# A change to a kernel

A Trainium2 kernel in raw Bass. Each change is traced through the code before it is run; then its result is given, and at the end why.

## The inputs

From the reference program:

~~~python
kernel_name = 'mk_macaron_d1_jaxref_r8_57dfd8'
~~~

The reference program's inputs, by name, type and shape:

~~~text
L0_attn_hidden_states: float32 [4, 1024, 128]
L0_attn_Wq: float32 [128, 128]
L0_attn_bq: float32 [128]
L0_attn_Wk: float32 [128, 128]
L0_attn_bk: float32 [128]
L0_attn_Wv: float32 [128, 128]
L0_attn_bv: float32 [128]
L0_attn_Wo: float32 [128, 128]
L0_attn_bo: float32 [128]
L0_ffn_gate_w: float32 [8, 128]
L0_ffn_w_gate: float32 [8, 512, 128]
L0_ffn_w_up: float32 [8, 512, 128]
L0_ffn_w_down: float32 [8, 128, 512]
~~~

## The kernel

This version passes the check below. Parts that the changes do not touch are left out, as marked.

~~~python
import numpy as np
import concourse.bass as bass
from concourse import mybir
from concourse.alu_op_type import AluOpType as ALU
from contextlib import ExitStack
F32 = mybir.dt.float32
BF16 = mybir.dt.bfloat16
I32 = mybir.dt.int32
ACT = mybir.ActivationFunctionType
AX = mybir.AxisListType
B, N, D = 4, 1024, 128
E, I = 8, 512
CAP = N // E * 2
H, HD = 16, 8
P = 128
CH = N // P
T = B * CH
# ... lines 18 to 21 left out
ROWS_H = HB * E
# ... lines 23 to 25 left out
NQ = B * G
# ... lines 27 to 72 left out
def program(nc, t, x1, out, zd, qk, vp, md, ud, dd, rd):
    ctx = ExitStack()
    with ctx:
# ... lines 76 to 100 left out
        ones = sb("ones", [P, P], F32)
# ... lines 102 to 112 left out
        affT = ZT[:, 0:N]
        aff = ZT[:, N:2 * N].rearrange("p (c j r) -> p c j r", c=CH, j=8)
        affc = sb("affc", [P, CH, ROWS_H], F32)
        affE = sb("affE", [P, P], F32)
        ge = sb("ge", [P, N], BF16)
# ... lines 118 to 138 left out
        half = sb("half", [P, CH, ROWS_H], F32)
# ... lines 140 to 151 left out
        cos = sb("cos", [P, N], F32)
        sin = sb("sin", [P, N], F32)
# ... lines 154 to 163 left out
        parts = sb("parts", [P, 2, 3, N], BF16)
        pair = sb("pair", [P, CH, 256], F32)
        Kst = [sb(f"Kst{i}", [P, 2, N], BF16) for i in range(2)]
        Qst = [sb(f"Qst{i}", [P, 2, N], BF16) for i in range(2)]
# ... lines 168 to 172 left out
        U = [sb(f"U{i}", [P, N], F32) for i in range(3)]
# ... lines 174 to 179 left out
        scr = sb("scr", [P, 4, N], F32)
        num, den = scr[:, 0:2, :], scr[:, 2:4, :]
        room = onehot[:, :, :, :].rearrange("p b c s -> p (b c s)").bitcast(F32).rearrange("p (i n) -> p i n", i=2)
        pairs = {4: (scr[:, 0, :], scr[:, 2, :]), 5: (scr[:, 1, :], scr[:, 3, :]), 6: (room[:, 0, :], room[:, 1, :]),
# ... lines 184 to 206 left out
        s_x = [sem(f"x{b}") for b in range(B)]
# ... lines 208 to 249 left out
        s_scat = [sem(f"scat{b}") for b in range(B)]
# ... lines 251 to 258 left out
        s_roped = sem("roped")
        s_hi = sem("hi")
        s_rest = sem("rest")
        s_mid = sem("mid")
        s_parts = sem("parts")
        s_partst = [sem(f"partst{i}") for i in range(2)]
# ... lines 265 to 275 left out
        s_S = sem("S")
        s_exp = sem("exp")
        s_pv = sem("pv")
        s_U = sem("U")
# ... lines 280 to 291 left out
        s_out = [sem(f"out{b}") for b in range(B)]
# ... lines 293 to 304 left out
        def tiles(i):
            return slice(i % B * CH, (i % B + 1) * CH)
        def nth(i):
            return i + 1 if i < 2 * B else i - 2
        def turned(i):
            b, g = i % B, 2 * (i % 2) + 1
            if i in (2 * B, 2 * B + 1):
                return s_lsub, b + 1
            if i // B == 1:
                return (s_side, side["s", 1 + g] + 1) if b < 2 else (s_win, win["T", g] + 1)
            return written(("f", i // 2 if i < B else i // 2 - 2, g))
# ... lines 316 to 324 left out
        def _(sp):
# ... lines 326 to 338 left out
            def store_z(i):
                sp.wait_ge(s_zlo, i + 1)
                sp.wait_ge(s_zhi, i + 1)
                sp.dma_start(zd_out[i % B], Z[:, i % 2 * CH:(i % 2 + 1) * CH, :]).then_inc(s_zst, 16)
# ... lines 343 to 358 left out
            for h in range(2):
                sp.dma_start(x1[h], t["x"][h * HB * N:(h + 1) * HB * N, :]).then_inc(s_copy, 16)
# ... lines 361 to 366 left out
            def store_parts(u):
                b, op = u // 2, u % 2
                sp.wait_ge(s_parts, u + 1)
                for g in range(G):
                    for r in range(2):
                        sp.dma_start(qk[op, b * G + g, r].rearrange("k p n -> p k n"),
                                     parts[32 * g + 16 * r:32 * g + 16 * r + 16, u % 2, :, :]).then_inc(s_partst[u % 2], 16)
# ... lines 374 to 380 left out
            def load(q):
                k = q % 3
                if q == 0:
                    sp.wait_ge(s_partst[0], 128)
                    sp.wait_ge(s_partst[1], 128)
                    sp.wait_ge(s_vst, 16)
                    sp.wait_ge(s_rows, 6)
                if q == 2:
                    sp.wait_ge(s_vst, 16 * B)
                    sp.wait_ge(s_rows, 8)
                if q == G:
                    for i in range(2):
                        sp.wait_ge(s_partst[i], 128 * B)
# ... lines 394 to 401 left out
            def maxima(q):
                k = q % 3
                sp.wait_ge(s_mT, q + 1)
                sp.dma_start(md, mT[:, :]).then_inc(s_md, 16)
                sp.wait_ge(s_md, 16 * q + 16)
                for r in range(2):
                    sp.dma_start(Qst[k][64 * r + 48:64 * r + ROWS, :, :],
                                 md.rearrange("(j r t c) n -> r t j (c n)", j=2, r=2, t=3)[r]).then_inc(s_mrow[k], 16)
# ... lines 410 to 425 left out
            def store_inverse(b):
                sp.wait_ge(s_inv, b + 1)
                rows = 16 if b < B - 1 else 12
                sp.dma_start(rd[b % 2, 0:rows].rearrange("r (s n) -> (r s) n", n=P), dens[0:8 * rows, :]).then_inc(s_rd, 16)
            def load_inverse(b):
                sp.wait_ge(s_rd, 16 * b + 16)
                for r in range(16 if b < B - 1 else 12):
                    sp.dma_start(den[8 * r:8 * r + 8, b % 2, :], rd[b % 2, r].partition_broadcast(8)).then_inc(s_den[b % 2], 16)
            def last_group(half):
                cols = slice(half * 512, (half + 1) * 512)
                sp.wait_ge(s_U, 2 * NQ + half)
                for h in range(4):
                    sp.dma_start(tail[half][4 * h:4 * h + 4, :],
                                 U[(NQ - 1) % 3][32 * h + 8:32 * h + 9, cols]).then_inc(s_tail, 16)
                for h in range(4):
                    sp.dma_start(num[96 + 8 * h:104 + 8 * h, 1, cols], U[(NQ - 1) % 3][32 * h:32 * h + 8, cols]).then_inc(s_tailnum[half], 16)
            tail_rows = dd[NQ - 1].rearrange("h n -> (h n)").rearrange("(i r n) -> i r n", i=2, n=P)
            def store_tail(half):
                sp.wait_ge(s_tailinv, half + 1)
                sp.dma_start(tail_rows[half], tail[half][:, :]).then_inc(s_taild, 16)
            def load_tail(half):
                cols = slice(half * 512, (half + 1) * 512)
                sp.wait_ge(s_taild, 16 * half + 16)
                for h in range(4):
                    sp.dma_start(den[96 + 8 * h:104 + 8 * h, 1, cols],
                                 tail_rows[half].rearrange("r n -> (r n)")[512 * h:512 * h + 512].partition_broadcast(8)
                                 ).then_inc(s_tailden[half], 16)
# ... lines 453 to 471 left out
            for b in range(2, B):
# ... lines 473 to 477 left out
            maxima(0)
# ... lines 479 to 482 left out
            maxima(1)
            for q in range(1, NQ):
# ... lines 485 to 492 left out
                if q == 3:
                    sp.wait_ge(s_roped, 8)
# ... lines 495 to 498 left out
                if q + 1 < NQ:
                    maxima(q + 1)
# ... lines 501 to 508 left out
            load_results(B - 1)
            last_group(0)
            store_inverse(B - 1)
            store_tail(0)
            load_inverse(B - 1)
            load_tail(0)
            last_group(1)
            store_tail(1)
            load_tail(1)
            write_out(2)
            write_out(3)
            load_weights(18)
            store_z(10)
            store_z(11)
            for j in range(19, NIT):
                load_weights(j)
        @block.gpsimd
        def _(pool):
            GP = nc.gpsimd
            GP.memset(ones[:, :], 1.0).then_inc(s_fill, 1)
            GP.memset(halves[:, :, :], 0.5).then_inc(s_fill, 1)
            rows = [(vst, 1.0), (onesm[:, :, :], 1.0)]
            for i in range(2):
                rows += [(Kst[i][64 * r + 32:64 * r + 64, :, :], -1.0) for r in range(2)]
            for n, (a, value) in enumerate(rows):
                GP.memset(a, value).then_inc(s_rows, 1)
                pool.wait_ge(s_rows, n + 1)
            def gather(j):
                p = j % 2
                if j % E == 0:
                    pool.wait_ge(s_zst, 32 * (j // E + 1))
                pool.wait_ge(s_idx, j + 1)
                if j >= 2:
                    pool.wait_ge(s_xtr, j - 1)
                pool.sem_inc(s_held, 1)
                for k in range(HB * SH):
                    pool.indirect_dma_start(
                        xg[p][:, k, :], None, zd[j // E % 2], bass.IndirectOffsetOnAxis(idx[j % 6][:, k:k + 1], 0)
                    ).then_inc(s_gath[p], 16)
            def scatter(j):
                acc = x1[j // E] if j < RUN else out
                rows = idxo if j >= NIT - E else idx
                if j == 0:
                    pool.wait_ge(s_copy, 32)
                for k in range(HB * SH):
                    b = batches(j)[k // SH]
                    if k % SH == 0:
                        if j >= RUN and j % E == 0:
                            pool.wait_ge(s_out[b], 16)
                        if adds_before(j):
                            pool.wait_ge(s_scat[b], adds_before(j))
                    if j % RUN == RUN - 1:
                        pool.wait_ge(*((s_scaled, 3 * (j // RUN) + k + 1) if k < 3 else (s_ye, j + 1)))
                    elif k == 0:
                        pool.wait_ge(s_ye, j + 1)
                    pool.sem_inc(s_held, 1)
                    pool.indirect_dma_start(
                        acc, bass.IndirectOffsetOnAxis(rows[j % 6][:, k:k + 1], 0),
                        ye[j % 2][:, k, :], None, compute_op=ALU.add
                    ).then_inc(s_scat[batches(j)[k // SH]], 16)
            def gains(hh):
                v = vals[hh % 2][:, :, :, :].rearrange("p t e k -> p (t e) k")
                flat = lambda a: a[:, :, :].rearrange("p c r -> p (c r)")
                pool.wait_ge(s_const, 16 * 8)
                pool.wait_ge(s_affc, hh + 1)
                if hh >= 2:
                    pool.wait_ge(s_comp, E * (hh - 1))
                n = 6 * hh
                GP.tensor_tensor(half[:, :, :], affc[:, :, :], halves[:, :, :], ALU.mult).then_inc(s_vals, 1)
                pool.wait_ge(s_vals, n + 1)
                GP.tensor_copy(v[:, :, 2], flat(half)).then_inc(s_vals, 1)
                pool.wait_ge(s_vals, n + 2)
                GP.tensor_tensor(flat(res[0]), flat(half), v[:, :, 2], ALU.subtract).then_inc(s_vals, 1)
                pool.wait_ge(s_vals, n + 3)
                GP.tensor_copy(v[:, :, 3], flat(res[0])).then_inc(s_vals, 1)
                pool.wait_ge(s_vals, n + 4)
                GP.tensor_tensor(flat(res[1]), flat(res[0]), v[:, :, 3], ALU.subtract).then_inc(s_vals, 1)
                pool.wait_ge(s_vals, n + 5)
                GP.tensor_copy(v[:, :, 4], flat(res[1])).then_inc(s_vals, 1)
            def rest(u):
                a, b = pairs.get(u, (scr[:, u % 2, :], scr[:, 2 + u % 2, :]))
                pool.wait_ge(s_hi, u + 1)
                GP.tensor_tensor(b, a, parts[:, u % 2, 0, :], ALU.subtract).then_inc(s_rest, 1)
            def lowest(u):
# ... lines 593 to 598 stand in the diff
                GP.tensor_tensor(a, a, (cos, sin)[i][:, :], ALU.mult).then_inc(s_mul, 1)
            def add_products(u):
                a, b = pairs[u]
                pool.wait_ge(s_mul, 2 * (u - 3))
                GP.tensor_tensor(a, a, b, ALU.add).then_inc(s_roped, 1)
            def maxima(q):
                pool.wait_ge(s_mx, q + 1)
                pool.wait_ge(s_mt, q + 1)
                GP.tensor_tensor(mparts[:, :, 0, :], mx[:, :, :], onesm[:, :, :], ALU.mult).then_inc(s_pool, 1)
                pool.wait_ge(s_pool, 3 * q + 1)
                GP.tensor_tensor(mres[:, :, :], mx[:, :, :], mparts[:, :, 0, :], ALU.subtract).then_inc(s_pool, 1)
                pool.wait_ge(s_pool, 3 * q + 2)
                GP.tensor_tensor(mparts[:, :, 1, :], mres[:, :, :], onesm[:, :, :], ALU.mult).then_inc(s_pool, 1)
                pool.wait_ge(s_pool, 3 * q + 3)
                GP.tensor_tensor(mparts[:, :, 2, :], mres[:, :, :], mparts[:, :, 1, :], ALU.subtract).then_inc(s_mp, 1)
            def add_bias(b):
                pool.wait_ge(s_zhi, B + b + 1)
                for n in range(b * CH, (b + 1) * CH):
                    last = GP.tensor_tensor(X[:, n, :], X[:, n, :], bo[:, :], ALU.add)
                last.then_inc(s_xb, 1)
            chain = [0]
            def link(ins):
                chain[0] += 1
                ins.then_inc(s_gp, 1)
                pool.wait_ge(s_gp, chain[0])
            def fold(result, a):
                width = a.shape[-1]
                while width > 2:
                    width //= 2
                    low, high = a[..., 0:width], a[..., width:2 * width]
                    link(GP.tensor_tensor(low, low, high, ALU.add))
                link(GP.tensor_tensor(result, a[..., 0], a[..., 1], ALU.add))
            def normalise_sums(i):
                b = i % B
                x, z = X[:, tiles(i), :], Z[:, i % 2 * CH:(i % 2 + 1) * CH, :]
                wide = lambda a: a[:, :].unsqueeze(2).to_broadcast([P, CH, D])
                pool.wait_ge(*was_read(("p", b, 1)))
                pool.wait_ge(*turned(i - 2))
                pool.wait_ge(s_zst, 64 if i < 10 else 96)
                pool.wait_ge(s_parts, 8)
                link(GP.tensor_tensor(terms[:, :, 0:D // 2], x[:, :, 0:D // 2], x[:, :, D // 2:D], ALU.add))
                fold(xsum[:, :], terms[:, :, 0:D // 2])
                link(GP.tensor_scalar(xmean[:, :], xsum[:, :], 1.0 / D, None, ALU.mult))
                link(GP.tensor_tensor(z, x, wide(xmean), ALU.subtract))
                link(GP.tensor_tensor(terms, z, z, ALU.mult))
                fold(xsum[:, :], terms)
                link(GP.tensor_scalar(xvar[:, :], xsum[:, :], 1.0 / D, EPS, ALU.mult, ALU.add))
            def normalise_rows(i):
                z = Z[:, i % 2 * CH:(i % 2 + 1) * CH, :]
                link(GP.tensor_scalar(guess[:, :].bitcast(I32), xvar[:, :].bitcast(I32), -0.5, 1597463007.0, ALU.mult, ALU.add))
                for n in range(4):
                    link(GP.tensor_tensor(error[:, :], guess[:, :], guess[:, :], ALU.mult))
                    link(GP.tensor_tensor(error[:, :], error[:, :], xvar[:, :], ALU.mult))
                    link(GP.tensor_scalar(error[:, :], error[:, :], -0.5, 1.5, ALU.mult, ALU.add))
                    link(GP.tensor_tensor(guess[:, :], guess[:, :], error[:, :], ALU.mult))
                for part, sem in ((slice(0, 4), s_zlo), (slice(4, 8), s_zhi)):
                    GP.tensor_tensor(z[:, part, :], z[:, part, :], guess[:, part].unsqueeze(2).to_broadcast([P, 4, D]),
                                     ALU.mult).then_inc(sem, 1)
                    pool.wait_ge(sem, i + 1)
            def normalise(i):
                normalise_sums(i)
                normalise_rows(i)
            def logits(b, experts):
                z = Z[:, b * CH:(b + 1) * CH, :]
                pool.wait_ge(s_gate_rows, 16)
                for e in experts:
                    for i in range(2):
                        last = GP.tensor_tensor(both[:, i, :, :], z, gate_rows[:, e + i, :].unsqueeze(1).to_broadcast([P, CH, D]),
                                                ALU.mult)
                    link(last)
                    fold(scores[:, b, e:e + 2, :], both)
            def below_largest(b):
                ts = slice(b * CH, (b + 1) * CH)
                by_token = scores[:, b, :, :].rearrange("p e t -> p t e")
                pool.wait_ge(s_lmax, 1)
                GP.tensor_tensor(lsub[:, ts, :], by_token, lmax[:, ts].unsqueeze(2).to_broadcast([P, CH, E]),
                                 ALU.subtract).then_inc(s_lsub, 1)
            def affinities():
                pool.wait_ge(s_lexp, 3)
                link(GP.tensor_tensor(lsub[:, :, 0:E // 2], lexp[:, :, 0:E // 2], lexp[:, :, E // 2:E], ALU.add))
                fold(lsum[:, :], lsub[:, :, 0:E // 2])
                pool.sem_inc(s_lsum, 1)
                pool.wait_ge(s_lrec, 1)
                for b in range(HB):
                    ts = slice(b * CH, (b + 1) * CH)
                    last = GP.tensor_tensor(aff[:, :, :, b * E:(b + 1) * E],
                                            lexp[:, ts, :].unsqueeze(2).to_broadcast([P, CH, 8, E]),
                                            lrec[:, ts].unsqueeze(2).unsqueeze(3).to_broadcast([P, CH, 8, E]), ALU.mult)
                last.then_inc(s_aff, 1)
                for b in range(HB):
                    ts = slice(b * CH, (b + 1) * CH)
                    last = GP.tensor_tensor(affc[:, :, b * E:(b + 1) * E], lexp[:, ts, :],
                                            lrec[:, ts].unsqueeze(2).to_broadcast([P, CH, E]), ALU.mult)
                last.then_inc(s_affc, 1)
            pool.wait_ge(s_fill, 2)
            gains(0)
            gather(0)
            gather(1)
            pool.wait_ge(s_aconst, 16 * 10)
            GP.tensor_tensor(bvb[:, :], ones[:, :], bvc[:, 0:1].to_broadcast([P, D]), ALU.mult).then_inc(s_bvb, 1)
            for it in range(RUN):
                if it + 2 < RUN:
                    gather(it + 2)
                if it:
                    scatter(it - 1)
                if it == 2:
                    gains(1)
            scatter(RUN - 1)
            rest(2)
            rest(3)
            lowest(2)
            lowest(3)
            product(4, 0)
            product(4, 1)
            add_products(4)
            product(5, 0)
            maxima(0)
            product(5, 1)
            add_products(5)
            rest(4)
            product(6, 0)
            product(6, 1)
            lowest(4)
            add_products(6)
            pool.wait_ge(s_vst, 16 * B)
            pool.wait_ge(s_roped, 7)
            for r in range(2):
                GP.memset(Kst[2][64 * r + 32:64 * r + 64, :, :], -1.0).then_inc(s_rows, 1)
                pool.wait_ge(s_rows, 7 + r)
# ... lines 728 to 736 stand in the diff
                pool.wait_ge(s_den[b % 2], 256 * (b // 2 + 1))
                GP.tensor_tensor(num[:, b % 2, :], num[:, b % 2, :], den[:, b % 2, :], ALU.mult).then_inc(s_ctx, 1)
# ... lines 739 to 749 stand in the diff
                    normalise(8)
                if q == 9:
                    logits(0, (0, 2))
                if q == 10:
                    logits(0, (4, 6))
                if q == 11:
                    normalise(9)
                if q == 12:
                    logits(1, (0, 2))
                if q == 13:
                    logits(1, (4, 6))
                    pool.sem_inc(s_logits, 1)
                    below_largest(0)
                    below_largest(1)
                if q == 14:
                    affinities()
                    gains(2)
            gather(RUN)
            gather(RUN + 1)
            for it in range(RUN, NIT):
                if it == RUN:
                    normalise_sums(10)
                if it + 2 < NIT:
                    gather(it + 2)
                if it == RUN:
                    normalise_rows(10)
                if it > RUN:
                    scatter(it - 1)
                if it == 19:
                    gains(3)
            scatter(NIT - 1)
            for b in range(B):
                pool.wait_ge(s_scat[b], 512)
        @block.scalar
        def _(act):
            S = nc.scalar
            def deviation(i):
                act.wait_ge(s_ve, nth(i))
                S.activation(sd[:, tiles(i)], veps[:, tiles(i)], ACT.Sqrt).then_inc(s_sd, 1)
            def normalise(i, first=0, end=CH):
                act.wait_ge(s_shift, nth(i))
                if i >= 2 and not first:
                    act.wait_ge(*turned(i - 2))
                    if i in (2, 3, 4, 5, 10, 11):
                        act.wait_ge(s_zst, 32 * min(i // 2, 3))
                for n in range(first, end):
                    r = i % B * CH + n
                    last = S.activation(Z[:, i % 2 * CH + n, :], X[:, r, :], ACT.Identity, bias=shift[:, r:r + 1], scale=rstd[:, r:r + 1])
                    if n == CH // 2 - 1:
                        last.then_inc(s_zlo, 1)
                if end == CH:
                    last.then_inc(s_zhi, 1)
            def front(hh, n):
                key = ("f", hh, n)
                if n < 4:
                    act.wait_ge(*written(key))
                    S.activation(ZT[:, n * 512:(n + 1) * 512], bank_of_use(key), ACT.Copy).then_inc(s_room, 1)
                elif n == 4:
                    act.wait_ge(*((s_lsub, 2) if hh == 2 else was_read(key)))
                    S.activation(lexp[:, :, :], lsub[:, :, :], ACT.Exp).then_inc(s_lexp, 1)
                elif n < 7:
                    act.wait_ge(*written(key))
                    S.activation(affT[:, (n - 5) * 512:(n - 4) * 512], bank_of_use(key), ACT.Copy).then_inc(s_room, 1)
            def values_out(u, bank):
                if u % 2 == 0 and u >= 2:
                    act.wait_ge(s_vst, 16 * (u // 2))
                if u == 0:
                    act.wait_ge(s_rows, 1)
                for g in range(G):
                    last = S.activation(vst[:, g, 4 * (u % 2):4 * (u % 2) + 4, :, 0:8],
                                        bank.rearrange("p (k g h d) -> p g k h d", k=4, g=4, h=4)[:, g], ACT.Copy)
                return last
            def high(u):
                act.wait_ge(s_roped, u + 1)
                if u >= 2:
                    act.wait_ge(s_partst[u % 2], 128 * (u // 2))
                S.activation(parts[:, u % 2, 0, :], pairs[u][0] if u in pairs else scr[:, u % 2, :], ACT.Copy).then_inc(s_hi, 1)
            def middle(u):
                act.wait_ge(s_rest, u + 1)
                S.activation(parts[:, u % 2, 1, :], pairs[u][1] if u in pairs else scr[:, 2 + u % 2, :], ACT.Copy).then_inc(s_mid, 1)
            def setup(m):
# ... lines 831 to 834 left out
                elif m >= 5 and (m - 5) % 5 == 4:
# ... lines 836 to 838 left out
                    high(u)
            def between(it, k):
# ... lines 841 to 867 left out
                if (it, k) == (13, 1):
                    middle(0)
                if (it, k) == (14, 1):
                    middle(1)
# ... lines 872 to 898 left out
                    if u == 0:
                        between(it, 0)
                    if u == 1:
                        between(it, 1)
                        if it - 1 in SEARCH:
                            outputs(it - 1)
                        between(it, 2)
                    if u == 2:
                        if not last:
                            turn_tokens(it + 1)
                        between(it, 3)
                between(it, 4)
            deviation(0)
            normalise(0, 4)
            front(0, 0)
            front(0, 1)
            deviation(1)
            normalise(1, 4)
            for n in range(2, 8):
                front(0, n)
            act.wait_ge(s_lexp, 1)
            S.activation(warm[:, :], sd[:, 0:8], ACT.Silu)
            turn_tokens(0)
            for it in range(RUN):
                expert(it)
            middle(2)
            middle(3)
            def window_use(key):
                act.wait_ge(s_win, win[key] + 1)
                return pS[:, win[key] % 3, :]
            def turned_half(g):
                S.activation(ZT[:, g * 512:(g + 1) * 512], window_use(("T", g)), ACT.Copy).then_inc(s_winr, 1)
            def projected(u, i):
                if u < 6 and i == 0:
                    act.wait_ge(s_rest, u - 1)
                if u < 6 and i == 2:
                    act.wait_ge(s_parts, u - 1)
                if u == 6 and i == 0:
                    act.wait_ge(s_comp, RUN)
                bias = (bq, br)[i // 2]
                S.activation(pairs[u][i // 2][:, i % 2 * 512:(i % 2 + 1) * 512], window_use(("PR", u, i)), ACT.Identity,
                             bias=bias[:, u % 2:u % 2 + 1]).then_inc(s_winr, 1)
            def value_rows(u):
                act.wait_ge(s_v, u - 3)
                values_out(u, pO[:, :]).then_inc(s_vs, 1)
            deviation(6)
            deviation(7)
            act.wait_ge(s_sd, 8)
            S.activation(warm[:, :], sd[:, 0:8], ACT.Exp)
            normalise(6)
            turned_half(0)
            turned_half(1)
            normalise(7)
            for i in range(4):
                projected(4, i)
            value_rows(4)
            turned_half(2)
            turned_half(3)
            for i in range(4):
                projected(5, i)
            value_rows(5)
            for i in range(4):
                projected(6, i)
            value_rows(6)
            high(4)
            act.wait_ge(s_win, win["m",] + 1)
            act.nop().then_inc(s_mt, 1)
            S.activation(mT[:, :], pS[0:96, win["m",] % 3, 0:64].bitcast(BF16), ACT.Copy).then_inc(s_mT, 1)
            act.wait_ge(s_mT, 1)
            act.nop().then_inc(s_winr, 1)
            for i in range(4):
                projected(7, i)
            value_rows(7)
            high(5)
            middle(4)
            act.nop().then_inc(s_exp, 2)
            for k in range(3):
                act.nop().then_inc(s_ust[k], 16)
            act.nop().then_inc(s_U, 1)
            def result(q, half):
# ... lines 979 to 984 stand in the diff
                for s in range(16):
                    for j in range(2):
                        act.wait_ge(s_S, 32 * q + 2 * s + j + 1)
                        act.wait_ge(s_pv, 16 * q + s + 1)
                        for r in range(2):
                            S.activation(Pt[:, s % 4, j, r * 512:(r + 1) * 512], pS[:, bank_of(k, 4 * s + 2 * j + r), :], ACT.Exp,
                                         scale=SCALE).then_inc(s_exp, 1)
                        if j and s == 1 and q:
                            result(q - 1, 1)
                        if j and s == 9:
                            result(q, 0)
                        if 4 * s + 2 * j + 2 == TURN and q + 1 < NQ:
# ... lines 997 to 1012 stand in the diff
                group(q)
            act.wait_ge(s_pv, 16 * NQ + 1)
            turn_tokens(RUN)
            result(NQ - 1, 1)
            act.wait_ge(s_sd, 8)
            S.activation(warm[:, :], sd[:, 0:8], ACT.Silu)
            for it in range(RUN, NIT):
                expert(it)
        @block.tensor
        def _(pe):
            M = nc.tensor
            done = [0]
            def open_bank(key):
                if key in ring:
                    pe.wait_ge(s_Ar, ring[key] + 1)
                else:
                    assert side[key] == done[0], key
                    done[0] += 1
                    if side[key] >= 7:
                        pe.wait_ge(s_room, side[key])
                return bank_of_use(key), written(key)[0]
            def front(hh, n):
                bank, sem = open_bank(("f", hh, n))
                i = 2 * hh + (n // 2 if n < 4 else 0) + (4 if hh >= 2 else 0)
                if n < 4:
                    pe.wait_ge((s_zlo, s_zhi)[n % 2], i + 1)
                    for k in range(4):
                        last = M.transpose(bank[:, k * P:(k + 1) * P], Z[:, 4 * n + k, :], ident[:, :])
                elif n == 4:
                    if hh:
                        pe.wait_ge(*was_read(("f", hh, 3)))
                    for k in range(0 if hh else CH, HT):
                        if hh == 0 and k % 4 == 0:
                            pe.wait_ge(*was_read(("f", 0, k // 4)))
                        last = M.matmul(bank[:, k * E:(k + 1) * E], ZT[:, k * P:(k + 1) * P], gate_t[:, :], start=True, stop=True)
                elif n < 7:
                    if n == 5:
                        pe.wait_ge(s_aff, hh + 1)
                    for k in range(4):
                        last = M.transpose(bank[:, k * P:(k + 1) * P], aff[:, 4 * (n - 5) + k, :, :].rearrange("p j r -> p (j r)"),
                                           ident[:, :])
                elif n == 7:
                    pe.wait_ge(s_affc, hh + 1)
                    for k in range(4):
                        last = M.matmul(bank[32 * k:32 * k + 32, 0:P], affc[:, 2 * k:2 * k + 2, :].rearrange("p c r -> p (c r)"), ident[:, :],
                                        start=True, stop=True, tile_position=(0, 32 * k))
                elif n < 8 + ROUNDS:
                    pe.wait_ge(s_cnt, (ROUNDS + 2) * hh + n - 7)
                    last = M.matmul(bank[:, 0:1], same_try[:, :], passed[:, :], start=True, stop=True)
                elif n == 8 + ROUNDS:
                    pe.wait_ge(s_cnt, (ROUNDS + 2) * hh + ROUNDS + 1)
                    M.matmul(bank[:, 0:1], same_row[:, :], cgt[:, :], start=True, stop=True)
                    last = M.matmul(bank[:, 1:2], earlier[:, :], ceq[:, :], start=True, stop=True)
                elif n == 9 + ROUNDS:
                    pe.wait_ge(s_cnt, (ROUNDS + 2) * hh + ROUNDS + 2)
                    last = M.matmul(bank[:, 0:1], earlier[:, :], csel[:, :], start=True, stop=True)
                else:
                    pe.wait_ge(s_slotp, hh + 1)
                    last = M.matmul(bank[:, 0:P], slotp[:, :], identb[:, :], start=True, stop=True)
                last.then_inc(sem, 1)
            def project(op, w, a, bank):
                return M.matmul(bank, w[:, op, :], ZT[:, a * 512:(a + 1) * 512], start=True, stop=True)
            def project_values(u, bank):
                b, op = u // 2, u % 2
                for k in range(4):
                    c = b % 2 * CH + 4 * op + k
                    last = M.matmul(bank[:, k * D:(k + 1) * D], ZT[:, c * P:(c + 1) * P], wv[:, :], start=True, stop=True)
                return last
            def setup(m):
                bank, sem = open_bank(("s", m))
                if m == 0:
                    pe.wait_ge(s_aconst, 16 * 10)
                    pe.wait_ge(s_bvb, 1)
                    for op in range(2):
                        M.matmul(bank[:, op * D:(op + 1) * D], wqT[:, op, :], turn[:, :], start=True, stop=True)
                    M.matmul(bank[:, 256:258], turn[:, :], bq[:, :], start=True, stop=True)
                    last = M.matmul(bank[:, 384:512], bvb[:, :], wo[:, :], start=True, stop=True)
                elif m < 5:
                    pe.wait_ge((s_zhi, s_zlo)[m % 2], 4 + (m - 1) // 2 + 1)
                    for k in range(4):
# ... lines 1093 to 1196 left out
            def warm_up(count):
                for n in range(count):
                    M.matmul(pY[:, 0:P], ones[:, :], ones[:, :], start=True, stop=True)
# ... lines 1200 to 1219 left out
            def piece(q, a):
                k, j, c, half = q % 3, a // 16, (a // 2) % 8, a % 2
                pe.wait_ge(s_Ar, ring[q, a] + 1)
                for r in range(2):
                    last = M.matmul(pA[ring[q, a] % 2][:, r, :], Qst[k][64 * r:64 * r + 48, j, c * P:(c + 1) * P],
                                    Kst[k][64 * r:64 * r + 48, j, half * 512:(half + 1) * 512], start=True, stop=True)
# ... lines 1226 to 1334 left out
        def _(dve):
# ... lines 1336 to 1343 left out
            def moments(i):
                if i == 0:
                    dve.wait_ge(s_first, 16)
                elif i < B:
                    dve.wait_ge(s_x[i], 16)
                elif i < 2 * B:
                    dve.wait_ge(s_x[i % B], 32)
                else:
                    dve.wait_ge(*was_read(("p", i % B, 1)))
                ts = range(i % B * CH, (i % B + 1) * CH)
# ... lines 1354 to 1362 left out
            def scale_and_shift(i):
                dve.wait_ge(s_sd, nth(i))
                link(V.reciprocal(rstd[:, tiles(i)], sd[:, tiles(i)]))
                V.scalar_tensor_tensor(shift[:, tiles(i)], mv[:, tiles(i), 0], -1.0, rstd[:, tiles(i)], ALU.mult, ALU.mult).then_inc(s_shift, 1)
# ... lines 1367 to 1375 left out
            def front(hh, n):
# ... lines 1377 to 1385 left out
                if n == 4:
                    logits = bank[:, 0:HT * E].rearrange("p (t e) -> p t e", e=E)
                    link(V.reduce_max(lmax[:, :], logits, AX.X))
                    V.tensor_tensor(lsub[:, :, :], logits, lmax[:, :].unsqueeze(2).to_broadcast([P, HT, E]),
# ... lines 1390 to 1396 left out
                elif n < 8 + ROUNDS:
                    r = n - 8
                    V.tensor_scalar(step[:, :], bank[:, 0:1], float(1 << (3 * (ROUNDS - 1 - r))), None, ALU.mult).then_inc(signal_read(key), 1)
# ... lines 1400 to 1408 left out
                elif n == 8 + ROUNDS:
                    V.tensor_scalar(need[:, :], bank[:, 0:1], -1.0, float(CAP), ALU.mult, ALU.add)
                    V.tensor_copy(eqoff[:, :], bank[:, 1:2]).then_inc(signal_read(key), 1)
                    dve.wait_ge(*was_read(key))
                    link(V.tensor_tensor_scan(eqrank[:, :], ones[:, :], eq[:, :], eqoff[:, :], ALU.mult, ALU.add))
                    link(V.scalar_tensor_tensor(seleq[:, :], eqrank[:, :], need[:, :], eq[:, :], ALU.is_le, ALU.mult))
                    V.scalar_tensor_tensor(sel[:, :], gt[:, :], 1.0, seleq[:, :], ALU.mult, ALU.add,
                                           accum_out=csel[:, :]).then_inc(s_cnt, 1)
                elif n == 9 + ROUNDS:
                    V.tensor_copy(seloff[:, :], bank[:, 0:1]).then_inc(signal_read(key), 1)
                    dve.wait_ge(*was_read(key))
                    link(V.tensor_tensor_scan(rank[:, :], ones[:, :], sel[:, :], seloff[:, :], ALU.mult, ALU.add))
                    V.tensor_tensor(slotp[:, :], rank[:, :], sel[:, :], ALU.mult).then_inc(s_slotp, 1)
# ... lines 1422 to 1425 left out
            def affinities(hh):
# ... lines 1427 to 1430 left out
                for b in range(HB):
                    ts = slice(b * CH, (b + 1) * CH)
                    last = V.tensor_tensor(aff[:, :, :, b * E:(b + 1) * E],
                                           lexp[:, ts, :].unsqueeze(2).to_broadcast([P, CH, 8, E]),
                                           lrec[:, ts].unsqueeze(2).unsqueeze(3).to_broadcast([P, CH, 8, E]), ALU.mult)
                last.then_inc(s_aff, 1)
                for b in range(HB):
                    ts = slice(b * CH, (b + 1) * CH)
                    last = V.tensor_tensor(affc[:, :, b * E:(b + 1) * E], lexp[:, ts, :],
                                           lrec[:, ts].unsqueeze(2).to_broadcast([P, CH, E]), ALU.mult)
# ... lines 1441 to 1448 left out
            def pick(j):
# ... lines 1450 to 1459 left out
                if j >= NIT - E:
                    V.tensor_scalar(idxo[r][:, :], row[:, :], float(HB * N), None, ALU.add)
            def outputs(j):
# ... lines 1463 to 1466 left out
                for k in range(HB * SH):
                    last = V.tensor_scalar(ye[j % 2][:, k, :], pY[:, k * D:(k + 1) * D], gain[j % 6][:, k:k + 1], None, ALU.mult)
                last.then_inc(s_ye, 1)
            def last_outputs(j):
                for b in batches(j - 2):
                    dve.wait_ge(s_scat[b], adds_before(j - 2) + 32)
                for k in range(HB * SH):
                    dve.wait_ge(*((s_part, 3 * (j // RUN) + k + 1) if k < 3 else (s_down, j + 1)))
                    V.tensor_scalar(ye[j % 2][:, k, :], last_bank[k][:, 0:D], gain[j % 6][:, k:k + 1], None,
                                    ALU.mult).then_inc(s_scaled if k < 3 else s_ye, 1)
            def hidden(it, u):
# ... lines 1478 to 1482 left out
                V.tensor_tensor(hid[it % 2][:, u, :], sg[:, u % 2, :], pU[u % 2], ALU.mult).then_inc(s_hid, 1)
            def setup(m):
# ... lines 1485 to 1498 left out
                if i == 0 and u >= 2:
                    dve.wait_ge(s_rest, u - 1)
                if i == 2 and u >= 2:
                    dve.wait_ge(s_parts, u - 1)
                bias, angle = ((bq, cos), (br, sin))[i // 2]
                V.scalar_tensor_tensor(scr[:, 2 * (i // 2) + u % 2, cols], sidebank, bias[:, op:op + 1], angle[:, cols],
                                       ALU.add, ALU.mult).then_inc(s_room, 1)
# ... lines 1506 to 1508 left out
            def rest(u):
                dve.wait_ge(s_hi, u + 1)
                V.tensor_tensor(scr[:, 2 + u % 2, :], scr[:, u % 2, :], parts[:, u % 2, 0, :], ALU.subtract).then_inc(s_rest, 1)
            def lowest(u):
                dve.wait_ge(s_mid, u + 1)
                V.tensor_tensor(parts[:, u % 2, 2, :], scr[:, 2 + u % 2, :], parts[:, u % 2, 1, :], ALU.subtract).then_inc(s_parts, 1)
            def add_products(u):
                V.tensor_tensor(scr[:, u % 2, :], scr[:, u % 2, :], scr[:, 2 + u % 2, :], ALU.add).then_inc(s_roped, 1)
# ... lines 1517 to 1522 left out
            def invert_tail(half):
                dve.wait_ge(s_tail, 64 * half + 64)
                V.reciprocal(tail[half][:, :], tail[half][:, :]).then_inc(s_tailinv, 1)
            def context(b, half):
                cols = slice(half * 512, (half + 1) * 512)
                V.tensor_tensor(num[:, b % 2, cols], num[:, b % 2, cols], den[:, b % 2, cols], ALU.mult).then_inc(s_ctx, 1)
# ... lines 1529 to 1535 left out
            def between(it, k):
# ... lines 1537 to 1551 left out
                if (it, k) == (13, 0):
                    rest(0)
                if (it, k) == (13, 2):
                    lowest(0)
                if (it, k) == (14, 0):
                    rest(1)
                if (it, k) == (14, 2):
                    lowest(1)
# ... lines 1560 to 1612 left out
            for n in range(4):
                last = V.tensor_scalar(Z[:, n, :], X[:, n, :], mv[:, n, 0:1], rstd[:, n:n + 1], ALU.subtract, ALU.mult)
# ... lines 1615 to 1617 left out
            for n in range(CH, CH + 4):
                last = V.tensor_scalar(Z[:, n, :], X[:, n, :], mv[:, n, 0:1], rstd[:, n:n + 1], ALU.subtract, ALU.mult)
# ... lines 1620 to 1629 left out
            def piece(q, a):
                k, j, c, half = q % 3, a // 16, (a // 2) % 8, a % 2
                dve.wait_ge(s_A, ring[q, a] + 1)
                V.reduce_max(mx2[:, k, 2 * j:2 * j + 2, c, half], pA[ring[q, a] % 2][:, :, :], AX.X).then_inc(s_Ar, 1)
# ... lines 1634 to 1682 left out
def constants():
# ... lines 1684 to 1689 left out
    token[..., 1] = (np.arange(CH) * P)[None, :, None, None] + (np.arange(HB) * N)[None, None, :, None]
    digits = (np.minimum(eighth, 6) + 1)[:, None] << (3 * np.arange(ROUNDS)[::-1])[None, :]
    n = np.arange(N)
    angle = np.stack([n // 256, n % 256 // 16, n % 16]).astype(np.float32)
    shape = (H // 4, 2, HD, 2, N)
    cos, sin, turn = np.ones(shape, np.float32), np.zeros(shape, np.float32), np.zeros((P, P), np.float32)
# ... lines 1696 to 1701 left out
    return {
        "ident": np.eye(P, dtype=np.float32),
        "identb": np.eye(P, dtype=np.float32).astype(bf),
        "cos": cos.reshape(P, N),
        "sin": sin.reshape(P, N),
# ... lines 1707 to 1716 left out
def kernel(**inputs):
# ... lines 1718 to 1720 left out
    arrays = {
        "x": inputs["L0_attn_hidden_states"].reshape(B * N, D),
# ... lines 1723 to 1739 left out
    out = nc.dram_tensor("out_dram", (B * N, D), F32, kind="ExternalOutput").ap()
    def scratch(name, shape, dt=F32):
        return nc.dram_tensor(name, shape, dt).ap()
    program(nc, t, [scratch(f"x1{h}", (HB * N, D)) for h in range(2)], out, [scratch(f"zd{h}", (HB * N, D)) for h in range(2)],
            scratch("qk", (2, 4 * B, 2, 3, 16, N), BF16), scratch("vp", (4 * B, P, CH * 64)),
            scratch("md", (96, P), BF16), scratch("ud", (4 * B, 4, HD, N)), scratch("dd", (4 * B, 4, N)), scratch("rd", (2, 16, N)))
    r = run_bass_kernel_spmd(nc, [{f"{n}_dram": a for n, a in arrays.items()}], core_ids=[0])
    return r.results[0]["out_dram"].reshape(B, N, D)
~~~

## The check

Each version is built for the chip and then run in the instruction-level simulator with its race detector on. The run must end, and the outputs must be finite and agree with the reference within bounds. A version can fail by a data race, a semaphore race, a deadlock, NaN or inf, wrong values, a read of memory that it has not written, or a refusal by the build. The simulator fills memory that was never written with NaN and refuses most reads of bytes that still belong to an earlier tile.

## Change 1, to the kernel above

~~~diff
--- before.py
+++ after.py
@@ -593,6 +593,13 @@
                 b = pairs[u][1] if u in pairs else scr[:, 2 + u % 2, :]
                 pool.wait_ge(s_mid, u + 1)
                 GP.tensor_tensor(parts[:, u % 2, 2, :], b, parts[:, u % 2, 1, :], ALU.subtract).then_inc(s_parts, 1)
+            def own_part(u, i, ready):
+                a = pairs[u][i]
+                pool.wait_ge(*ready)
+                if i == 0:
+                    pool.wait_ge(s_partst[u % 2], 128 * (u // 2))
+                GP.tensor_tensor(parts[:, u % 2, i, :].rearrange("p (a n) -> p a n", n=P), a.rearrange("p (a n) -> p a n", n=P),
+                                 ones[:, :].unsqueeze(1).to_broadcast([P, N // P, P]), ALU.mult).then_inc((s_hi, s_mid)[i], 1)
             def product(u, i):
                 a = pairs[u][i]
                 pool.wait_ge(s_winr, win["PR", u, 2 * i + 1] + 1)
@@ -728,9 +735,18 @@
             product(7, 0)
             rest(5)
             product(7, 1)
+            own_part(5, 1, (s_rest, 6))
             lowest(5)
+            own_part(6, 0, (s_roped, 7))
+            rest(6)
+            maxima(1)
+            own_part(6, 1, (s_rest, 7))
+            lowest(6)
             add_products(7)
-            rest(6)
+            own_part(7, 0, (s_roped, 8))
+            rest(7)
+            own_part(7, 1, (s_rest, 8))
+            lowest(7)
             pool.wait_ge(s_wr, 1)
             def context(b):
                 pool.wait_ge(s_nd[b % 2], 32 * (b // 2 + 1))
@@ -739,11 +755,8 @@
             for q in range(1, NQ):
                 if q in (7, 11, 15):
                     context(q // 4 - 1)
-                maxima(q)
-                if q == 1:
-                    lowest(6)
-                    rest(7)
-                    lowest(7)
+                if q > 1:
+                    maxima(q)
                 if q <= B:
                     add_bias(q - 1)
                 if q == 8:
@@ -979,6 +992,8 @@
                 k = q % 3
                 act.wait_ge(s_pv, 16 * q + 8 * half + 12)
                 act.wait_ge(s_ust[k], 128 * (q // 3) + 16)
+                if (q, half) == (1, 0):
+                    act.wait_ge(s_parts, 2 * B)
                 S.activation(U[k][:, half * 512:(half + 1) * 512], pO[:, :], ACT.Copy).then_inc(s_U, 1)
             def group(q):
                 k = q % 3
@@ -997,16 +1012,6 @@
                             act.wait_ge(s_mt, q + 3)
                             act.wait_ge(s_md, 16 * q + 16)
                             S.activation(mT[:, :], pS[0:96, (65 * k + TURN) % 3, 0:64].bitcast(BF16), ACT.Copy).then_inc(s_mT, 1)
-                    if q == 0 and s == 8:
-                        middle(5)
-                    if q == 0 and s == 9:
-                        high(6)
-                    if q == 0 and s == 13:
-                        high(7)
-                    if q == 0 and s == 15:
-                        middle(6)
-                    if q == 1 and s == 2:
-                        middle(7)
                     if q == 13 and s == 10:
                         front(2, 4)
             for q in range(NQ):
~~~

### Trace

1. The hunks, in order.
 - Pool gains `own_part(u, i, ready)`: it reads `pairs[u][i]` and `ones`, writes `parts[:, u % 2, i, :]`, and increments `s_hi` or `s_mid`.
 - Pool's tail of the u=5..7 work is rewritten: own parts of 5, 6 and 7, with `rest`, `lowest` and `maxima(1)` placed among them. `add_products(7)` moves behind `maxima(1)`.
 - In Pool's q loop, `maxima(q)` runs only for q > 1, and `lowest(6)`, `rest(7)`, `lowest(7)` leave.
 - Act's `result(1, 0)` gains `wait_ge(s_parts, 8)`.
 - Act's group loses `middle(5)`, `high(6)`, `high(7)`, `middle(6)`, `middle(7)`.

2. Operand shapes. `parts[:, u % 2, i, :]` is [128, 1024] BF16, viewed as [128, 8, 128]. `a` takes the same view. `ones[:, :].unsqueeze(1).to_broadcast([P, 8, P])` has the same shape. `pairs[u][i]` was already passed whole to `tensor_tensor` in `rest` and `add_products`, so it is an access pattern and can be rearranged. All operands in use are SBUF: `scr`, `room`, and for u=7 an entry on a left-out line that Pool already reads and writes in `product(7, i)`. The Trainium skill's GPSIMD page excludes only PSUM. `ones` is filled by Pool's memset, and `wait_ge(s_fill, 2)` precedes the phase. Multiplying by 1.0 in fp32 and storing BF16 is the split already made in `maxima` with `onesm`. Any rounding error of the high part lands in the remainder, so the three parts still sum to the value.

3. Can `s_hi` be met by a wrong increment? Act still issues `high(4)` and `high(5)`, which bring it to 5 and 6. Pool's `rest(5)` waits for 6 before `own_part(6, 0)` adds the 7th. `rest(6)` waits for 7, `own_part(7, 0)` gives 8, and `rest(7)` waits for 8. Every handover is ordered.

4. `s_mid`: Act's last is `middle(4)`, value 5. Pool's `lowest(4)` waits for 5 and stands before `add_products(6)`, thus ahead of `own_part(5, 1)`, which gives 6. `lowest(5)` waits 6. Then `own_part(6, 1)` gives 7 and `own_part(7, 1)` gives 8, each followed by its `lowest`. `middle(5..7)` are gone from Act, so the total stays 8. `s_hi` also totals 8.

5. Overwriting `parts` before its store is finished. Each `store_parts` issues G*2 = 8 DMAs of 16, hence 128.
 - u=5, i=1: slot 1 held u=3. Act's `high(5)` waits `s_partst[1]` >= 256 (u=1, 3), and Pool saw its `s_hi` 6 in `rest(5)`. The order passes through Act.
 - u=6: `own_part(6, 0)` waits `s_partst[0]` >= 384, stores 0, 2, 4.
 - u=7: `s_partst[1]` >= 384, stores 1, 3, 5.
 Store 6 needs `s_parts` 7 and store 7 needs 8, both later on Pool, so they cannot fill these counts early. The low and middle parts follow behind the same waits.

6. Reads on Pool of Pool's own results. `own_part(5, 1)` waits `s_rest` 6, given by `rest(5)`. `own_part(6, 0)` waits `s_roped` 7. `rest(6)` overwrites `pairs[6][1]` after `s_hi` 7. `own_part(6, 1)` waits `s_rest` 7. `add_products(7)` waits `s_mul` 2*(7-3) = 8. `own_part(7, 0)` waits `s_roped` 8 and `own_part(7, 1)` waits `s_rest` 8. Each hazard has a completion semaphore.

7. `maxima` count: 0 in the earlier block, 1 in the new block, then q=2..15 in the loop. `maxima(1)` waits `s_pool` 4, 5, 6 after three from q=0. None is skipped or doubled. `maxima(1)` now precedes `wait_ge(s_wr, 1)`. It touches `mx`, `mparts`, `mres` and `onesm`, which `maxima(0)` touched before that wait too, with `s_mx` 2 and `s_mt` 2 guarding this trip.

8. Does the new order close a cycle? `maxima(1)` now stands behind `own_part(6, 0)`, which needs store 4. Before the change, Act's `high(6)` at s=9 of group 0 needed the same 384, and Pool's `rest(6)` waited for it ahead of `maxima(1)`. SP therefore reaches store 4 without `maxima(1)`. Store 5 was needed by `high(7)` in group 0 at s=13. Now it is needed only after Pool's `maxima(1)`, while `lowest(5)`, which feeds it, comes before. Whichever side of SP's own `maxima(1)` store 5 takes, its feed exists.

9. `add_products(7)` is now behind `s_mx` 2. Does the q=1 maximum need `s_roped` 8? Printed waiters for 8 are `own_part(7, 0)` and SP's `if q == 3`, which follows SP's `maxima(3)`. q=1 belongs to batch 0 and uses the parts of u=0 and 1. Act's `high(7)`, the earlier group-0 waiter, is removed. PE and DVE setup lines in this phase are partly left out; nothing printed there waits on `s_roped`.

10. Act's new wait: `result(1, 0)` runs in group 1 at s=9 and needs `s_parts` 8. Pool needs `maxima(1)`, whose result Act already demands in group 0 at TURN by `wait_ge(s_mt, q + 3)`. After that the u=7 chain needs store 5 and Pool only. `maxima(2)` now comes after `lowest(7)`, and none of that chain waits for Act in group 1. No cycle appears.

11. What did the removed Act calls protect? `middle(7)` waited `s_rest` 8 before `result(1, 0)` wrote `U[1]`. The new wait replaces it at a stronger point: `lowest(7)` is the last reader of `pairs[7]`, so any U buffer written from `result(1, 0)` on is free. `result(0, 0)` at s=9 and `result(0, 1)` in group 1 at s=1 write `U[0]`. In the old order, `high(7)` at s=13 and `middle(7)` still read `pairs[7]` after `result(0, 0)`, so that pair cannot lie in `U[0]`'s first half, and old `middle(7)` at s=2 came after `result(0, 1)` too. `high(6)`'s and `high(7)`'s store waits now sit on Pool, which does the writing. SP's later loads into `scr` follow the stores, which still wait on `s_parts`.

12. Weighing: semaphore totals, handovers and buffer reuse agree. The riskiest new access is Act's write of `U[1]` against Pool's late reads of `pairs[7]`, closed by `act.wait_ge(s_parts, 2 * B)`. The remaining doubt is a hidden dependence on `add_products(7)` ahead of `maxima(1)`, which would appear as a hang. The forecast is a pass.

Verdict before the run: it passes the check (chance of passing: 85 in 100).

### Result

The version passed the check. It also gave the right result on a Trainium2 chip.

## Why change 1 passed

A near version failed with a data race:

~~~text
RaceCondition: Single-core race (core 0)
WRITE(U1) without proper synchronization with prior op READ(U1) which is Pool instruction #191, but this WRITE is only synchronized with Pool instructions through #186.
Prior Instruction I-1678 :  PL TensorTensor wait:S[hi]>=8 out=[dt.float32@U2_set:[[1024, 128], [1, 1024]]] in=[dt.float32@U1_set:[[1024, 128], [1, 1024]], dt.bfloat16@parts_set+3072:[[6144, 128], [1, 1024]]] op=AluOpType.subtract  update:S[rest]++1
Current Instruction I-3586 : ACT Activation wait:S[ust1]>=16 out=[dt.float32@U1_set:[[1024, 128], [1, 512]]] in=[dt.float32@pO_set:[[512, 128], [1, 512]], 0, 1, 0] func=ActivationFunctionType.Copy  update:S[U]++1
~~~

From that version to this one:

~~~diff
--- before.py
+++ after.py
@@ -993,4 +993,6 @@
                 act.wait_ge(s_pv, 16 * q + 8 * half + 12)
                 act.wait_ge(s_ust[k], 128 * (q // 3) + 16)
+                if (q, half) == (1, 0):
+                    act.wait_ge(s_parts, 2 * B)
                 S.activation(U[k][:, half * 512:(half + 1) * 512], pO[:, :], ACT.Copy).then_inc(s_U, 1)
             def group(q):
~~~

The weakest place was the reuse of U buffers. The near version's message shows `rest(7)` on Pool (`wait:S[hi]>=8`, `update:S[rest]++1`) reading U1 and writing U2, so those are the two tiles of `pairs[7]`. The colliding write is Act's `result(1, 0)` into `U[1]`, 512 columns wide.

The change removes `middle(7)` from group 1 at s == 2. Its `act.wait_ge(s_rest, u + 1)` means 8, which only `rest(7)` supplies, and it stood before `result(1, 0)` at s == 9. That wait ordered Act behind the read of U1. Without it, Act knows Pool only through #186, while `rest(7)` is #191. The waits left in `result`, on `s_pv` and `s_ust`, order nothing against `rest(7)`.

This version adds `act.wait_ge(s_parts, 2 * B)`, that is 8. The eighth increment comes from `lowest(7)`, which waits on `s_mid` 8 from `own_part(7, 1)`, which waits on `s_rest` 8. So `rest(7)` has completed before U1 is overwritten.

The rule comes from the message: a write needs semaphore ordering after an earlier read of the same bytes by another engine. The wait closes no cycle, since Pool's chain up to `lowest(7)` needs nothing that Act issues from `result(1, 0)` on. The chip run also gave the right result.

The trace in hindsight. The forecast was right. Step 11 decided it: it found that `middle(7)` had held `s_rest` 8 ahead of `result(1, 0)` and that the new wait on `s_parts` 8 takes its place. It did not know where `pairs[7]` lies, a left-out line; the near message now gives U1 and U2, which agrees with its argument against `U[0]`. Steps 8 and 9 rested partly on unprinted SP, PE and DVE order, and step 11's remark on "SP's later loads into `scr`" rested on unprinted lines. The passing simulator run settles the doubt about a hang from moving `add_products(7)` behind `maxima(1)`, and the chip run also ended.

To carry over. When a block is moved from one engine to another, list the waits the first engine loses with it, and check each later write by that engine into the moved block's buffers for a wait that still covers their last read.
